# Start-up pair-weight placement: PSUM banks for the pieces, and which engine drains them

A Trainium2 kernel in raw Bass, reviewed for correctness before it was run.

## The reference

~~~python
import numpy as np
import jax
import jax.numpy as jnp
def _softmax(x, axis=-1):
    return jax.nn.softmax(x, axis=axis)
def _gelu(x):
    return jax.nn.gelu(x, approximate=True)
def _silu(x):
    return jax.nn.silu(x)
def _sigmoid(x):
    return jax.nn.sigmoid(x)
def _layernorm(x, axis=-1, eps=1e-05):
    m = jnp.mean(x, axis=axis, keepdims=True)
    v = jnp.var(x, axis=axis, keepdims=True)
    return (x - m) / jnp.sqrt(v + eps)
def _scatter_add(tgt, idx, src, axis=0):
    return tgt.at[idx].add(src)
def _segment_sum(src, seg, n):
    return jax.ops.segment_sum(src, seg, n)
kernel_name = 'mk_dlrm_tower_d1_rec_r8_f53d0b'
def setup_inputs(seed: int=0):
    np.random.seed(seed)
    _w = jnp.asarray
    def _rec_inputs():
        import jax
        import jax.numpy as jnp
        _tk = jax.random.key(seed)
        dense_ctx = jax.random.normal(jax.random.fold_in(_tk, 190), (2048, 16), jnp.float32)
        ids = jnp.stack([jax.random.randint(jax.random.fold_in(_tk, 200 + f), (2048,), 0, v, jnp.int32) for f, v in enumerate([12500, 1000, 12500, 12500, 1250, 1250, 12500, 1250, 12500, 1000, 12500, 125000, 125000, 125000, 1000, 1250, 1250, 1250, 1250, 1000, 125000, 125000, 12500, 125000, 1000, 12500, 1000, 1250, 12500, 1000, 12500, 1000, 1000, 12500, 12500, 1000, 1250, 12500, 1250, 1000])], axis=1)
        tbl_0 = 0.05 * jax.random.normal(jax.random.fold_in(_tk, 500 + 0), (12500, 32), jnp.float32)
        tbl_1 = 0.05 * jax.random.normal(jax.random.fold_in(_tk, 500 + 1), (1000, 32), jnp.float32)
        tbl_2 = 0.05 * jax.random.normal(jax.random.fold_in(_tk, 500 + 2), (12500, 32), jnp.float32)
        tbl_3 = 0.05 * jax.random.normal(jax.random.fold_in(_tk, 500 + 3), (12500, 32), jnp.float32)
        tbl_4 = 0.05 * jax.random.normal(jax.random.fold_in(_tk, 500 + 4), (1250, 32), jnp.float32)
        tbl_5 = 0.05 * jax.random.normal(jax.random.fold_in(_tk, 500 + 5), (1250, 32), jnp.float32)
        tbl_6 = 0.05 * jax.random.normal(jax.random.fold_in(_tk, 500 + 6), (12500, 32), jnp.float32)
        tbl_7 = 0.05 * jax.random.normal(jax.random.fold_in(_tk, 500 + 7), (1250, 32), jnp.float32)
        tbl_8 = 0.05 * jax.random.normal(jax.random.fold_in(_tk, 500 + 8), (12500, 32), jnp.float32)
        tbl_9 = 0.05 * jax.random.normal(jax.random.fold_in(_tk, 500 + 9), (1000, 32), jnp.float32)
        tbl_10 = 0.05 * jax.random.normal(jax.random.fold_in(_tk, 500 + 10), (12500, 32), jnp.float32)
        tbl_11 = 0.05 * jax.random.normal(jax.random.fold_in(_tk, 500 + 11), (125000, 32), jnp.float32)
        tbl_12 = 0.05 * jax.random.normal(jax.random.fold_in(_tk, 500 + 12), (125000, 32), jnp.float32)
        tbl_13 = 0.05 * jax.random.normal(jax.random.fold_in(_tk, 500 + 13), (125000, 32), jnp.float32)
        tbl_14 = 0.05 * jax.random.normal(jax.random.fold_in(_tk, 500 + 14), (1000, 32), jnp.float32)
        tbl_15 = 0.05 * jax.random.normal(jax.random.fold_in(_tk, 500 + 15), (1250, 32), jnp.float32)
        tbl_16 = 0.05 * jax.random.normal(jax.random.fold_in(_tk, 500 + 16), (1250, 32), jnp.float32)
        tbl_17 = 0.05 * jax.random.normal(jax.random.fold_in(_tk, 500 + 17), (1250, 32), jnp.float32)
        tbl_18 = 0.05 * jax.random.normal(jax.random.fold_in(_tk, 500 + 18), (1250, 32), jnp.float32)
        tbl_19 = 0.05 * jax.random.normal(jax.random.fold_in(_tk, 500 + 19), (1000, 32), jnp.float32)
        tbl_20 = 0.05 * jax.random.normal(jax.random.fold_in(_tk, 500 + 20), (125000, 32), jnp.float32)
        tbl_21 = 0.05 * jax.random.normal(jax.random.fold_in(_tk, 500 + 21), (125000, 32), jnp.float32)
        tbl_22 = 0.05 * jax.random.normal(jax.random.fold_in(_tk, 500 + 22), (12500, 32), jnp.float32)
        tbl_23 = 0.05 * jax.random.normal(jax.random.fold_in(_tk, 500 + 23), (125000, 32), jnp.float32)
        tbl_24 = 0.05 * jax.random.normal(jax.random.fold_in(_tk, 500 + 24), (1000, 32), jnp.float32)
        tbl_25 = 0.05 * jax.random.normal(jax.random.fold_in(_tk, 500 + 25), (12500, 32), jnp.float32)
        tbl_26 = 0.05 * jax.random.normal(jax.random.fold_in(_tk, 500 + 26), (1000, 32), jnp.float32)
        tbl_27 = 0.05 * jax.random.normal(jax.random.fold_in(_tk, 500 + 27), (1250, 32), jnp.float32)
        tbl_28 = 0.05 * jax.random.normal(jax.random.fold_in(_tk, 500 + 28), (12500, 32), jnp.float32)
        tbl_29 = 0.05 * jax.random.normal(jax.random.fold_in(_tk, 500 + 29), (1000, 32), jnp.float32)
        tbl_30 = 0.05 * jax.random.normal(jax.random.fold_in(_tk, 500 + 30), (12500, 32), jnp.float32)
        tbl_31 = 0.05 * jax.random.normal(jax.random.fold_in(_tk, 500 + 31), (1000, 32), jnp.float32)
        tbl_32 = 0.05 * jax.random.normal(jax.random.fold_in(_tk, 500 + 32), (1000, 32), jnp.float32)
        tbl_33 = 0.05 * jax.random.normal(jax.random.fold_in(_tk, 500 + 33), (12500, 32), jnp.float32)
        tbl_34 = 0.05 * jax.random.normal(jax.random.fold_in(_tk, 500 + 34), (12500, 32), jnp.float32)
        tbl_35 = 0.05 * jax.random.normal(jax.random.fold_in(_tk, 500 + 35), (1000, 32), jnp.float32)
        tbl_36 = 0.05 * jax.random.normal(jax.random.fold_in(_tk, 500 + 36), (1250, 32), jnp.float32)
        tbl_37 = 0.05 * jax.random.normal(jax.random.fold_in(_tk, 500 + 37), (12500, 32), jnp.float32)
        tbl_38 = 0.05 * jax.random.normal(jax.random.fold_in(_tk, 500 + 38), (1250, 32), jnp.float32)
        tbl_39 = 0.05 * jax.random.normal(jax.random.fold_in(_tk, 500 + 39), (1000, 32), jnp.float32)
        _rk = jax.random.fold_in(_tk, 7)
        W_top1 = 0.0354441 * jax.random.normal(jax.random.fold_in(_tk, 801), (796, 512), jnp.float32)
        W_top2 = 0.0441942 * jax.random.normal(jax.random.fold_in(_tk, 802), (512, 256), jnp.float32)
        W_top3 = 0.0625 * jax.random.normal(jax.random.fold_in(_tk, 803), (256, 1), jnp.float32)
        b_top1 = jnp.zeros((512,), jnp.float32)
        b_top2 = jnp.zeros((256,), jnp.float32)
        return (dense_ctx, ids, tbl_0, tbl_1, tbl_2, tbl_3, tbl_4, tbl_5, tbl_6, tbl_7, tbl_8, tbl_9, tbl_10, tbl_11, tbl_12, tbl_13, tbl_14, tbl_15, tbl_16, tbl_17, tbl_18, tbl_19, tbl_20, tbl_21, tbl_22, tbl_23, tbl_24, tbl_25, tbl_26, tbl_27, tbl_28, tbl_29, tbl_30, tbl_31, tbl_32, tbl_33, tbl_34, tbl_35, tbl_36, tbl_37, tbl_38, tbl_39, W_top1, b_top1, W_top2, b_top2, W_top3)
    dense_ctx, ids, tbl_0, tbl_1, tbl_2, tbl_3, tbl_4, tbl_5, tbl_6, tbl_7, tbl_8, tbl_9, tbl_10, tbl_11, tbl_12, tbl_13, tbl_14, tbl_15, tbl_16, tbl_17, tbl_18, tbl_19, tbl_20, tbl_21, tbl_22, tbl_23, tbl_24, tbl_25, tbl_26, tbl_27, tbl_28, tbl_29, tbl_30, tbl_31, tbl_32, tbl_33, tbl_34, tbl_35, tbl_36, tbl_37, tbl_38, tbl_39, W_top1, b_top1, W_top2, b_top2, W_top3 = _rec_inputs()
    def _L0_rec_setup():
        import jax, jax.numpy as jnp
        import numpy as np
        NUM_FIELDS = 40
        _I_IDX, _J_IDX = np.triu_indices(NUM_FIELDS, k=1)
        key = jax.random.key(seed)
        k1, k2 = jax.random.split(key)
        batch, num_fields, embed_dim = (1024, NUM_FIELDS, 32)
        num_interactions = num_fields * (num_fields - 1) // 2
        embeddings = jax.random.normal(k1, (batch, num_fields, embed_dim), dtype=jnp.float32)
        W = jax.random.normal(k2, (num_interactions, embed_dim, embed_dim), dtype=jnp.float32)
        return {'embeddings': embeddings, 'W': W}
    _L0_rec_all = _L0_rec_setup()
    _L0_rec_in = {k: v for k, v in _L0_rec_all.items() if k in ('W',)}
    del _L0_rec_all
    return {'dense_ctx': dense_ctx, 'ids': ids, 'tbl_0': tbl_0, 'tbl_1': tbl_1, 'tbl_2': tbl_2, 'tbl_3': tbl_3, 'tbl_4': tbl_4, 'tbl_5': tbl_5, 'tbl_6': tbl_6, 'tbl_7': tbl_7, 'tbl_8': tbl_8, 'tbl_9': tbl_9, 'tbl_10': tbl_10, 'tbl_11': tbl_11, 'tbl_12': tbl_12, 'tbl_13': tbl_13, 'tbl_14': tbl_14, 'tbl_15': tbl_15, 'tbl_16': tbl_16, 'tbl_17': tbl_17, 'tbl_18': tbl_18, 'tbl_19': tbl_19, 'tbl_20': tbl_20, 'tbl_21': tbl_21, 'tbl_22': tbl_22, 'tbl_23': tbl_23, 'tbl_24': tbl_24, 'tbl_25': tbl_25, 'tbl_26': tbl_26, 'tbl_27': tbl_27, 'tbl_28': tbl_28, 'tbl_29': tbl_29, 'tbl_30': tbl_30, 'tbl_31': tbl_31, 'tbl_32': tbl_32, 'tbl_33': tbl_33, 'tbl_34': tbl_34, 'tbl_35': tbl_35, 'tbl_36': tbl_36, 'tbl_37': tbl_37, 'tbl_38': tbl_38, 'tbl_39': tbl_39, 'W_top1': W_top1, 'b_top1': b_top1, 'W_top2': W_top2, 'b_top2': b_top2, 'W_top3': W_top3, 'L0_rec_W': _L0_rec_in['W']}
def reference(dense_ctx, ids, tbl_0, tbl_1, tbl_2, tbl_3, tbl_4, tbl_5, tbl_6, tbl_7, tbl_8, tbl_9, tbl_10, tbl_11, tbl_12, tbl_13, tbl_14, tbl_15, tbl_16, tbl_17, tbl_18, tbl_19, tbl_20, tbl_21, tbl_22, tbl_23, tbl_24, tbl_25, tbl_26, tbl_27, tbl_28, tbl_29, tbl_30, tbl_31, tbl_32, tbl_33, tbl_34, tbl_35, tbl_36, tbl_37, tbl_38, tbl_39, W_top1, b_top1, W_top2, b_top2, W_top3, L0_rec_W):
    import jax
    import jax.numpy as jnp
    def _L0_rec_ref(embeddings, W):
        import jax, jax.numpy as jnp
        import numpy as np
        NUM_FIELDS = 40
        _I_IDX, _J_IDX = np.triu_indices(NUM_FIELDS, k=1)
        vi = embeddings[:, _I_IDX, :]
        vj = embeddings[:, _J_IDX, :]
        return jnp.einsum('bke,kef,bkf->bk', vi, W, vj)
    e = jnp.stack([tbl_0[ids[:, 0]], tbl_1[ids[:, 1]], tbl_2[ids[:, 2]], tbl_3[ids[:, 3]], tbl_4[ids[:, 4]], tbl_5[ids[:, 5]], tbl_6[ids[:, 6]], tbl_7[ids[:, 7]], tbl_8[ids[:, 8]], tbl_9[ids[:, 9]], tbl_10[ids[:, 10]], tbl_11[ids[:, 11]], tbl_12[ids[:, 12]], tbl_13[ids[:, 13]], tbl_14[ids[:, 14]], tbl_15[ids[:, 15]], tbl_16[ids[:, 16]], tbl_17[ids[:, 17]], tbl_18[ids[:, 18]], tbl_19[ids[:, 19]], tbl_20[ids[:, 20]], tbl_21[ids[:, 21]], tbl_22[ids[:, 22]], tbl_23[ids[:, 23]], tbl_24[ids[:, 24]], tbl_25[ids[:, 25]], tbl_26[ids[:, 26]], tbl_27[ids[:, 27]], tbl_28[ids[:, 28]], tbl_29[ids[:, 29]], tbl_30[ids[:, 30]], tbl_31[ids[:, 31]], tbl_32[ids[:, 32]], tbl_33[ids[:, 33]], tbl_34[ids[:, 34]], tbl_35[ids[:, 35]], tbl_36[ids[:, 36]], tbl_37[ids[:, 37]], tbl_38[ids[:, 38]], tbl_39[ids[:, 39]]], axis=1)
    z = _L0_rec_ref(e, L0_rec_W)
    z = z.reshape(z.shape[0], -1)
    h = jnp.concatenate([z, dense_ctx], axis=1)
    h = jnp.maximum(h @ W_top1 + b_top1, 0.0)
    h = jnp.maximum(h @ W_top2 + b_top2, 0.0)
    y = h @ W_top3
    return y
_drawn_inputs = setup_inputs
def setup_inputs(seed=0):
    import zlib
    import numpy as np
    out = dict(_drawn_inputs(seed))
    spreads = {'b_top1': (0.0, 0.1), 'b_top2': (0.0, 0.1)}
    factors = {}
    for name, (base, spread) in spreads.items():
        noise = np.random.default_rng([zlib.crc32(name.encode()), seed]).standard_normal(out[name].shape)
        drawn = base * np.exp(spread * noise) if base else spread * noise
        out[name] = jnp.asarray(drawn.astype(out[name].dtype))
    for name, factor in factors.items():
        out[name] = (out[name] * factor).astype(out[name].dtype)
    return out
~~~

## The kernel before

This version passed the check below.

~~~python
import numpy as np
import concourse.bass as bass
from concourse import mybir
from contextlib import ExitStack
FP32 = mybir.dt.float32
FP32R = mybir.dt.float32r
INT32 = mybir.dt.int32
ALU = mybir.AluOpType
ACT = mybir.ActivationFunctionType
P = 128
BATCH, FIELDS, DIM = 2048, 40, 32
DENSE, HID1, HID2 = 16, 512, 256
PAIRS = FIELDS * (FIELDS - 1) // 2
HALVES = 2
TB = HALVES * P
TILES = BATCH // TB
PER = P // DIM
STAGES = FIELDS // PER
LEFTS = FIELDS - 1
GROUPS = [(c, m) for c in range(STAGES) for m in range(c + 1)]
NG = len(GROUPS)
GROUPS_BEFORE = [c * (c + 1) // 2 for c in range(STAGES + 1)]
Z_SLOTS = P // (PER * PER)
Z_BLOCKS = -(-NG // Z_SLOTS)
SCRATCH = 3072
PROD_SLOTS = 3
EARLY_FROM = 16
TURNS = 3
def lefts(c, m):
    return [i for i in range(PER * m, PER * m + PER) if i < PER * c + PER - 1]
def first_stage(i):
    return (i + 1) // PER
def chunk_at(i, c):
    return sum(STAGES - first_stage(x) for x in range(i)) + c - first_stage(i)
CHUNKS = chunk_at(LEFTS - 1, STAGES - 1) + 1
def pair(i, j):
    return i * FIELDS - i * (i + 1) // 2 + j - i - 1
def new_lefts(c):
    return [i for i in range(PER * c - 1, PER * c + PER - 1) if i >= 0]
PE_BATCHES = 4
BATCH_ORDER = [0, 1, 4, 2, 5, 3, 6, 7, 8, 9]
PARTS_BEFORE = {0: 3}
PARTS_AFTER = {0: 6, 1: 7, 6: 8, 18: 9}
PARTS_AT = {0: 3, 3: 4, 8: 5, 14: 6, 21: 7, 28: 8, 37: 9, 43: STAGES, 47: STAGES + 1, 51: STAGES + 2}
TURNS_AT = {2: (-2, -1, 1), 3: (2, 3, 4), 4: (6, 7, 8), 5: (10, 11, 12), 6: (17, 18, 19), 7: (24, 25, 26),
            8: (32, 33, 34), 9: (41, 42, 43), STAGES: (46, 47, 48), STAGES + 1: (50, 51, 52)}
PARTS_AT_LAST = {0: 3, 5: 4, 11: 5, 17: 6, 24: 7, 32: 8, 41: 9}
TURNS_AT_LAST = {2: (-2, -1, 1), 3: (2, 3, 4), 4: (7, 8, 9), 5: (12, 13, 14), 6: (18, 19, 20),
                 7: (25, 26, 27), 8: (33, 34, 35), 9: (42, 43, 44)}
TURNS_BEFORE = 2 * TURNS + 2
HID1_AT = ((10, 12, 18, 20), (21, 22, 23, 25), (31, 33, 35, 36), (37, 40, 42, 44), (45, 47, 48, 49),
           (51, 52, 53, 54), (2, 4, 5, 7))
HID2_AT = ((13, 14, 15, 16), (27, 28, 29, 30))
HID2_AT_LAST = ((14, 15, 16, 17), (28, 29, 30, 31))
OUT_AT = (38, 39)
def slots(count, again):
    order = [k % count for k in range(again)]
    order.append(order[again + 1 - count])
    while len(order) < NG:
        order.append(next(x for x in range(count) if x not in order[len(order) - count + 1:]))
    return order
def last_in_slot(order):
    twice = order + order
    return [max(x for x in range(k + NG) if twice[x] == order[k]) - NG for k in range(NG)]
T_SLOT, PROD_SLOT = slots(2, 38), slots(PROD_SLOTS, 15)
T_LAST, PROD_LAST = last_in_slot(T_SLOT), last_in_slot(PROD_SLOT)
def pieces(c):
    width = STAGES - c
    parts = -(-width // PER)
    cuts = [width * x // parts for x in range(parts + 1)]
    return [(i, a, b - a) for i in new_lefts(c) for a, b in zip(cuts, cuts[1:])]
PIECES = [(c, *piece) for c in range(PE_BATCHES) for piece in pieces(c)]
PIECES_TO = [sum(x[0] <= c for x in PIECES) for c in range(PE_BATCHES)]
def prologue():
    piece = iter(range(PIECES_TO[2]))
    def some(n):
        return [("piece", p, 0) for _, p in zip(range(n), piece)]
    steps = [("weights", 0, 0), ("weights", 1, 0)] + some(4) + [("weights", 4, 0)] + some(2)
    steps += [("rows", 0, 0)] + some(3)
    steps += [("turn", 0, 0)] + some(2) + [("turn", 0, 1), ("weights", 2, 0)] + some(2) + [("turn", 0, 2)]
    steps += some(2) + [("weights", 5, 0)] + some(2) + [("rows", 1, 0)] + some(4)
    steps += [("turn", 1, 0)] + some(3) + [("turn", 1, 1)] + some(3) + [("turn", 1, 2)] + some(2)
    steps += [("rows", 2, 0), ("turn", 2, 0), ("turn", 2, 1)]
    return steps
PROLOGUE = prologue()
def jobs_of(first, last):
    jobs = {k: [] for k in range(NG)}
    if first:
        for p in range(PIECES_TO[2], PIECES_TO[3]):
            jobs[(p - PIECES_TO[2]) * 3 // len(pieces(3))].append(("piece", p, 0))
    for c, groups in (TURNS_AT_LAST if last else TURNS_AT).items():
        for x, k in enumerate(groups):
            if k >= 0 or not last:
                jobs[k % NG].append(("turn", c + (STAGES if k < 0 else 0), x))
    for t, groups in enumerate(HID1_AT):
        if t < Z_BLOCKS - 1 or not first:
            for m, k in enumerate(groups):
                jobs[k].append(("hid1", t, m))
    if not first:
        for m, groups in enumerate(HID2_AT_LAST if last else HID2_AT):
            for t, k in enumerate(groups):
                jobs[k].append(("hid2", m, t))
        for t, k in enumerate(OUT_AT):
            jobs[k].append(("out", 0, t))
    return jobs
JOBS = {(first, last): jobs_of(first, last) for first, last in ((True, False), (False, False), (False, True))}
TAIL = HID2 // P + 1
def z_rows():
    rows = np.full((P, Z_BLOCKS), PAIRS + DENSE, np.int32)
    for k, (c, m) in enumerate(GROUPS):
        for i in lefts(c, m):
            for s in range(PER):
                if PER * c + s > i:
                    rows[P // PER * (i % PER) + PER * (k % Z_SLOTS) + s, k // Z_SLOTS] = pair(i, PER * c + s)
    for d in range(DENSE):
        rows[P // PER * (d // PER) + PER * (Z_SLOTS - 1) + d % PER, Z_BLOCKS - 1] = PAIRS + d
    return rows
def constants():
    ones = np.zeros((P, Z_SLOTS, P // PER), np.float32)
    for p in range(P):
        for r in range(Z_SLOTS):
            ones[p, r, PER * r + p // DIM] = 1.0
    copy2 = np.zeros((PER, DIM, PER + 2, DIM), np.float32)
    for e in range(DIM):
        copy2[:, e, 2:4, e] = 1.0
    return {"ident": np.eye(P, dtype=np.float32), "ones": ones, "z_rows": z_rows(),
            "copy2": copy2.reshape(P, (PER + 2) * DIM)}
def dlrm_tower_kernel(nc, ids, tables, dense, w_pairs, w_top1, b_top1, w_top2, b_top2, w_top3,
                      ident_in, ones_in, z_rows_in, copy2_in, out):
    ids_v = ids.rearrange("(t h p) f -> p t h f", p=P, h=HALVES)
    dense_v = dense.rearrange("(t h p) (a d) -> t h p a d", p=P, h=HALVES, a=PER)
    out_v = out.rearrange("(t b) o -> t o b", b=TB)
    w2_v = w_top2.rearrange("(t p) n -> p t n", p=P)
    w_v = w_pairs.rearrange("k e f -> e k f")
    ctx = ExitStack()
    with ctx:
        def sb(name, shape, dt=FP32):
            return ctx.enter_context(nc.sbuf_tensor(name, shape, dt))
        def pb(name, shape):
            return ctx.enter_context(nc.psum_tensor(name, shape, FP32))
        def sem(name):
            return ctx.enter_context(nc.semaphore(name))
        w_split = sb("w_split", [P, CHUNKS, P], FP32R)
        w1 = sb("w1", [P, Z_BLOCKS, HID1])
        w3 = sb("w3", [P, HID2 // P])
        b1 = sb("b1", [P, HID1 // P])
        b2 = sb("b2", [P, HID2 // P])
        ident_r = sb("ident_r", [P, P], FP32R)
        ident = ident_r[:, :].bitcast(FP32)
        ones = sb("ones_sb", [P, Z_SLOTS, P // PER])
        rows_sb = sb("rows_sb", [P, Z_BLOCKS], INT32)
        ids_all = sb("ids_all", [P, TILES, HALVES, FIELDS], INT32)
        wide = [(STAGES - c) * P for c in range(STAGES)]
        raw, lo = {}, {}
        with ExitStack() as early:
            early.enter_context(nc.sbuf_tensor("before_raw", [P, EARLY_FROM, TB], FP32))
            for c in range(PE_BATCHES):
                raw[c] = early.enter_context(nc.sbuf_tensor(f"w_raw{c}", [P, wide[c]], FP32))
            w_hi_odd = early.enter_context(nc.sbuf_tensor("w_hi_odd", [P, wide[1]], FP32R))
        with ExitStack() as early:
            early.enter_context(nc.sbuf_tensor("before_lo", [P, EARLY_FROM, TB], FP32))
            for c in range(PE_BATCHES):
                lo[c] = early.enter_context(nc.sbuf_tensor(f"w_lo{c}", [P, wide[c]], FP32R))
        stack = sb("stack", [P, LEFTS, TB], FP32R)
        w_raw = [sb(f"w_raw_slot{x}", [P, wide[PE_BATCHES + x]]) for x in range(2)]
        with nc.sbuf_tensor("w_hi_even", [P, wide[0]], FP32R) as w_hi_even:
            pass
        h2_y = sb("h2_y", [P, wide[0]])
        w_hi = [sb(f"w_hi_slot{x}", [P, wide[PE_BATCHES + x]], FP32R) for x in range(2)]
        hi = {c: (w_hi_odd if c % 2 else w_hi_even) for c in range(PE_BATCHES)}
        for c in range(PE_BATCHES, STAGES):
            raw[c], lo[c], hi[c] = w_raw[c % 2], w_raw[c % 2], w_hi[c % 2]
        copy2 = sb("copy2_sb", [P, (PER + 2) * DIM], FP32R)
        ids_now = sb("ids_now", [P, HALVES, FIELDS], INT32)
        rows = sb("rows", [P, STAGES, HALVES, PER * DIM])
        hilo = sb("hilo", [P, 2, HALVES * PER, 2, 2, DIM], FP32R)
        right = sb("right", [P, 3, TB])
        prod = sb("prod", [P, PROD_SLOTS, PER, TB])
        dense_pad = sb("dense_pad", [P, HALVES, PER, P // PER])
        z = sb("z", [P, 2, TB])
        h1 = sb("h1", [P, HID1 // P, TB])
        h2 = h2_y[:, 0:HID2 // P * TB].rearrange("p (m b) -> p m b", b=TB)
        y = h2_y[0:1, HID2 // P * TB:HID2 // P * TB + TB]
        w2 = [w_raw[x][:, 0:2 * HID2].rearrange("p (t n) -> p t n", n=HID2) for x in range(2)]
        copy2_raw = prod[:, 0, 0, 0:(PER + 2) * DIM]
        ident_raw = prod[:, 0, 1, 0:P]
        t_ps = [pb(f"t_ps{s}", [P, PER, TB]) for s in range(2)]
        z_ps = pb("z_ps", [P, 2, TB])
        h1_ps = pb("h1_ps", [P, HID1 // P, TB])
        piece_ps = [h1_ps[:, 2 * x:2 * x + 2, :].rearrange("p m b -> p (m b)") for x in range(2)]
        aux_ps = pb("aux_ps", [P, 2, TB])
        ids_loaded = sem("ids_loaded")
        consts_loaded = sem("consts_loaded")
        mlp_loaded = sem("mlp_loaded")
        rows_loaded = sem("rows_loaded")
        w1_zeroed = sem("w1_zeroed")
        w1_loaded = sem("w1_loaded")
        raw_zeroed = sem("raw_zeroed")
        dense_zeroed = sem("dense_zeroed")
        dense_loaded = sem("dense_loaded")
        copy2_loaded = sem("copy2_loaded")
        copy2_ready = sem("copy2_ready")
        raw_loaded = [sem(f"raw_loaded{c}") for c in range(PE_BATCHES + 2)]
        raw_loaded += [raw_loaded[PE_BATCHES + c % 2] for c in range(PE_BATCHES + 2, STAGES)]
        lo_placed = [sem(f"lo_placed{x}") for x in range(2)]
        hi_placed = [sem(f"hi_placed{x}") for x in range(2)]
        piece_filled = sem("piece_filled")
        piece_taken = sem("piece_taken")
        w_hi_made = sem("w_hi_made")
        w_lo_made = sem("w_lo_made")
        ids_copied = sem("ids_copied")
        stages_begun = sem("stages_begun")
        gathered = [sem(f"gathered{c}") for c in range(STAGES)]
        hi_ready = sem("hi_ready")
        hilo_ready = sem("hilo_ready")
        turned = sem("turned")
        turn_taken = sem("turn_taken")
        t_ready = sem("t_ready")
        prod_ready = sem("prod_ready")
        prod_used = sem("prod_used")
        dense_used = sem("dense_used")
        z_taken = sem("z_taken")
        z_used = sem("z_used")
        h1_taken = sem("h1_taken")
        tail_filled = sem("tail_filled")
        tail_taken = sem("tail_taken")
        y_free = sem("y_free")
        y_stored = sem("y_stored")
        block = ctx.enter_context(nc.Block())
        MLP_LOADS = 5
        STAGE_INC = 16 * PER * HALVES
        STAGE_TURNS = STAGES * TURNS
        def right_slot(c):
            return 2 if c % STAGES == 1 else c % STAGES % 2
        def right_before(c):
            return {1: GROUPS_BEFORE[2] - NG, 0: GROUPS_BEFORE[9] - NG, 3: 0}.get(
                c % STAGES, GROUPS_BEFORE[c % STAGES - 1]) + c // STAGES * NG
        def before(c):
            return [x for x in range(PE_BATCHES, c) if x % 2 == c % 2] if c > PE_BATCHES + 1 else []
        def batch(c):
            for i in new_lefts(c):
                q = i + 1 - PER * c
                yield i, q, slice(q * DIM, (q + 1) * DIM)
        def raw_loads(c):
            return sum(16 * len(new_lefts(x)) for x in before(c) + [c])
        def placed(c):
            return 2 * raw_loads(c)
        def made(c):
            return BATCH_ORDER.index(c) + 1
        def load_batch(queue, c):
            for i, q, at in batch(c):
                queue.dma_start(
                    raw[c][at, q * DIM:(STAGES - c) * P].rearrange("e (k f) -> e k f", f=DIM),
                    w_v[:, pair(i, i + 1):pair(i, i + 1) + FIELDS - 1 - i, :],
                ).then_inc(raw_loaded[c], 16)
        @block.sync
        def _(sp):
            sp.dma_start(ids_all[:, :, :, :], ids_v).then_inc(ids_loaded, 16)
            def place_batch(c):
                sp.wait_ge(w_lo_made, made(c))
                for part, of, to in ((1, lo[c][:, :], lo_placed),
                                     (0, hi[c][:, :].bitcast(FP32), hi_placed)):
                    for i, _, at in batch(c):
                        for q in (2 * part, 2 * part + 1):
                            sp.dma_start(w_split[q * DIM:(q + 1) * DIM, chunk_at(i, c):
                                                 chunk_at(i, STAGES - 1) + 1, :].bitcast(FP32),
                                         of[at, 0:(STAGES - c) * P].rearrange("p (c x) -> p c x", x=P),
                                         ).then_inc(to[c % 2], 16)
            def load_dense(n):
                for h in range(HALVES):
                    sp.dma_start(dense_pad[:, h, :, P // PER - PER:P // PER],
                                 dense_v[n, h]).then_inc(dense_loaded, 16)
            sp.wait_ge(raw_zeroed, 1)
            load_batch(sp, 0)
            sp.wait_ge(raw_zeroed, 2)
            for c in BATCH_ORDER[1:PE_BATCHES + 2]:
                load_batch(sp, c)
            sp.wait_ge(dense_zeroed, 1)
            load_dense(0)
            for c in range(PE_BATCHES, STAGES):
                place_batch(c)
                if c + 2 < STAGES:
                    sp.wait_ge(lo_placed[c % 2], placed(c))
                    load_batch(sp, c + 2)
            for c in (STAGES - 2, STAGES - 1):
                sp.wait_ge(lo_placed[c % 2], placed(c))
                sp.dma_start(w2[c % 2], w2_v[:, 2 * (c % 2):2 * (c % 2) + 2, :]).then_inc(mlp_loaded, 16)
            with sp.Fori(1, TILES) as n:
                sp.wait_ge(dense_used, n)
                load_dense(n)
                sp.wait_ge(tail_taken, n * TAIL)
                sp.dma_start(out_v[n - 1], y).then_inc(y_stored, 16)
                sp.wait_ge(y_stored, n * 16)
                sp.sem_inc(y_free, 1)
            sp.wait_ge(tail_taken, TILES * TAIL)
            sp.dma_start(out_v[TILES - 1], y).then_inc(y_stored, 16)
            sp.wait_ge(y_stored, 16 * TILES)
        @block.gpsimd
        def _(pool):
            pool.wait_ge(ids_loaded, 16)
            def copy_ids(n, half):
                fields = slice(half * FIELDS // 2, (half + 1) * FIELDS // 2)
                nc.gpsimd.tensor_copy(ids_now[:, :, fields], ids_all[:, n, :, fields]).then_inc(ids_copied, 1)
                pool.wait_ge(ids_copied, n * 2 + half + 1)
            def tile(n, first):
                for c in range(STAGES):
                    if c in (0, 2):
                        half = c // 2
                        if not first:
                            for x in range(half * STAGES // 2, (half + 1) * STAGES // 2):
                                pool.wait_ge(gathered[x], n * STAGE_INC)
                        copy_ids(n, half)
                    if not first:
                        pool.wait_ge(turned, n * STAGE_TURNS + TURNS * (c + 1) - STAGE_TURNS)
                    pool.sem_inc(stages_begun, 1)
                    for f in range(PER):
                        for h in range(HALVES):
                            field = PER * c + f
                            nc.gpsimd.indirect_dma_start(
                                rows[:, c, h, f * DIM:(f + 1) * DIM], None, tables[field],
                                bass.IndirectOffsetOnAxis(ap=ids_now[:, h, field:field + 1], axis=0),
                            ).then_inc(gathered[c], 16)
                    if first and c == 2:
                        pool.wait_ge(rows_loaded, 16)
                        pool.wait_ge(w1_zeroed, 1)
                        for t in range(Z_BLOCKS):
                            nc.gpsimd.indirect_dma_start(
                                w1[:, t, :], None, w_top1,
                                bass.IndirectOffsetOnAxis(ap=rows_sb[:, t:t + 1], axis=0),
                                bounds_check=PAIRS + DENSE - 1, oob_is_err=False,
                            ).then_inc(w1_loaded, 16)
            tile(0, True)
            with pool.Fori(1, TILES) as n:
                tile(n, False)
        @block.scalar
        def _(act):
            act.dma_start(ident_raw, ident_in).then_inc(copy2_loaded, 16)
            act.dma_start(ones[:, :, :], ones_in).then_inc(consts_loaded, 16)
            act.dma_start(copy2_raw, copy2_in).then_inc(copy2_loaded, 16)
            act.dma_start(rows_sb[:, :], z_rows_in).then_inc(rows_loaded, 16)
            def load_mlp():
                with nc.allow_non_contiguous_dma(reason="a few columns of 128 values"):
                    act.dma_start(w3[:, :], w_top3.rearrange("(t p) o -> p (t o)", p=P)).then_inc(mlp_loaded, 16)
                    act.dma_start(b1[:, :], b_top1.rearrange("(t p) -> p t", p=P)).then_inc(mlp_loaded, 16)
                    act.dma_start(b2[:, :], b_top2.rearrange("(t p) -> p t", p=P)).then_inc(mlp_loaded, 16)
            def weights_hi(c):
                act.wait_ge(raw_loaded[c], raw_loads(c))
                if before(c):
                    act.wait_ge(hi_placed[c % 2], placed(before(c)[-1]))
                elif c in (2, 3):
                    act.wait_ge(piece_filled, PIECES_TO[c - 2])
                nc.scalar.activation(hi[c][:, 0:wide[c]], raw[c][:, 0:wide[c]], ACT.Copy).then_inc(w_hi_made, 1)
            def take_piece(p):
                c, i, first, chunks = PIECES[p]
                at = chunk_at(i, c) + first
                act.wait_ge(piece_filled, p + 1)
                nc.scalar.activation(w_split[:, at:at + chunks, :].rearrange("p c x -> p (c x)"),
                                     piece_ps[p % 2][:, 0:chunks * P], ACT.Copy).then_inc(piece_taken, 1)
            def rows_hi(n, c, fresh):
                act.wait_ge(gathered[c % STAGES], n * STAGE_INC + STAGE_INC * (1 + c // STAGES))
                if not fresh:
                    act.wait_ge(turned, n * STAGE_TURNS + TURNS * (c - 1))
                src = rows[:, c % STAGES].rearrange("p h (f e) -> p (h f) e", e=DIM)
                nc.scalar.activation(hilo[:, c % 2, :, :, 0, :],
                                     src.unsqueeze(2).to_broadcast([P, HALVES * PER, 2, DIM]),
                                     ACT.Copy).then_inc(hi_ready, 1)
            def take_turn(n, c, x, fresh):
                act.wait_ge(turned, n * STAGE_TURNS + TURNS * c + x + 1)
                if x < TURNS - 1:
                    i = PER * (c % STAGES) + 2 * x
                    wide = min(2, LEFTS - i)
                    nc.scalar.activation(stack[:, i:i + wide, :], aux_ps[:, 0:wide, :],
                                         ACT.Copy).then_inc(turn_taken, 1)
                else:
                    if not fresh:
                        act.wait_ge(prod_ready, n * NG + right_before(c))
                    nc.scalar.activation(right[:, right_slot(c), :], aux_ps[:, 0, :],
                                         ACT.Copy).then_inc(turn_taken, 1)
            def take_z(n, first, t):
                act.wait_ge(prod_used, n * NG + min(Z_SLOTS * (t + 1), NG))
                if t >= 2:
                    act.wait_ge(z_used, n * Z_BLOCKS + t - 1)
                elif not first:
                    act.wait_ge(z_used, n * Z_BLOCKS)
                nc.scalar.activation(z[:, t % 2, :], z_ps[:, 0, :], ACT.Copy).then_inc(z_taken, 1)
            def take_h1(n):
                act.wait_ge(z_used, n * Z_BLOCKS)
                for m in range(HID1 // P):
                    last = nc.scalar.activation(h1[:, m, :], h1_ps[:, m, :], ACT.Relu, bias=b1[:, m:m + 1])
                last.then_inc(h1_taken, 1)
            def take_tail(n, kind, m):
                act.wait_ge(tail_filled, n * TAIL + (m + 1 if kind == "hid2" else TAIL) - TAIL)
                if kind == "hid2":
                    nc.scalar.activation(h2[:, m, :], aux_ps[:, 0, :], ACT.Relu,
                                         bias=b2[:, m:m + 1]).then_inc(tail_taken, 1)
                else:
                    act.wait_ge(y_free, n)
                    nc.scalar.activation(y, aux_ps[0:1, 0, :], ACT.Copy).then_inc(tail_taken, 1)
            def tile(n, first, last):
                if not first:
                    take_z(n - 1, False, Z_BLOCKS - 1)
                for k, (c, m) in enumerate(GROUPS):
                    if first and k in PARTS_BEFORE:
                        weights_hi(PARTS_BEFORE[k])
                    parts_at = PARTS_AT_LAST if last else PARTS_AT
                    if k in parts_at:
                        rows_hi(n, parts_at[k], fresh=False)
                    for kind, x, y_ in JOBS[first, last][k]:
                        if kind == "piece":
                            take_piece(x)
                        elif kind == "turn":
                            take_turn(n, x, y_, fresh=first and x == 3)
                        elif kind == "hid1" and x == Z_BLOCKS - 1 and y_ == HID1 // P - 1:
                            take_h1(n)
                        elif (kind == "hid2" and y_ == HID1 // P - 1) or (kind == "out" and y_ == HID2 // P - 1):
                            take_tail(n, kind, x)
                    if k > 0 and k % Z_SLOTS == 0:
                        take_z(n, first, k // Z_SLOTS - 1)
                    if first and k in PARTS_AFTER:
                        weights_hi(PARTS_AFTER[k])
            act.wait_ge(copy2_loaded, 32)
            nc.scalar.activation(ident_r[:, :], ident_raw, ACT.Copy)
            nc.scalar.activation(copy2[:, :], copy2_raw, ACT.Copy).then_inc(copy2_ready, 1)
            for kind, x, y_ in PROLOGUE:
                if kind == "weights":
                    weights_hi(x)
                elif kind == "rows":
                    rows_hi(0, x, fresh=x < 2)
                elif kind == "piece":
                    take_piece(x)
                else:
                    take_turn(0, x, y_, fresh=x < 2)
            load_mlp()
            tile(0, True, False)
            act.wait_ge(mlp_loaded, 16 * MLP_LOADS)
            with act.Fori(1, TILES - 1) as n:
                tile(n, False, False)
            tile(TILES - 1, False, True)
            take_z(TILES - 1, False, Z_BLOCKS - 1)
            take_h1(TILES)
            for kind, m in [("hid2", m) for m in range(HID2 // P)] + [("out", 0)]:
                take_tail(TILES, kind, m)
        @block.vector
        def _(dve):
            nc.vector.memset(raw[0][0:DIM, P:wide[0]], 0.0)
            nc.vector.memset(raw[0][:, 0:P], 0.0).then_inc(raw_zeroed, 1)
            for c in range(1, PE_BATCHES + 2):
                last = nc.vector.memset(raw[c][:, 0:P], 0.0)
            last.then_inc(raw_zeroed, 1)
            nc.vector.memset(dense_pad[:, :, :, :], 0.0).then_inc(dense_zeroed, 1)
            nc.vector.memset(w1[:, :, :], 0.0).then_inc(w1_zeroed, 1)
            dve.sem_inc(y_free, 1)
            def weights_lo(c):
                dve.wait_ge(w_hi_made, made(c))
                nc.vector.tensor_tensor(lo[c][:, 0:wide[c]], raw[c][:, 0:wide[c]],
                                        hi[c][:, 0:wide[c]].bitcast(FP32), ALU.subtract).then_inc(w_lo_made, 1)
            def rows_lo(n, c):
                dve.wait_ge(hi_ready, n * STAGES + c + 1)
                src = rows[:, c % STAGES].rearrange("p h (f e) -> p (h f) e", e=DIM)
                nc.vector.tensor_tensor(hilo[:, c % 2, :, :, 1, :],
                                        src.unsqueeze(2).to_broadcast([P, HALVES * PER, 2, DIM]),
                                        hilo[:, c % 2, :, :, 0, :].bitcast(FP32),
                                        ALU.subtract).then_inc(hilo_ready, 1)
            def tile(n, first, last):
                for k, (c, m) in enumerate(GROUPS):
                    if m == 0:
                        dve.wait_ge(turn_taken, n * STAGE_TURNS + TURNS * (c + 1))
                    g = len(lefts(c, m))
                    dve.wait_ge(t_ready, n * NG + k + 1)
                    if PROD_LAST[k] >= 0 or not first:
                        dve.wait_ge(prod_used, n * NG + PROD_LAST[k] + 1)
                    nc.vector.tensor_tensor(
                        prod[:, PROD_SLOT[k], 0:g, :], t_ps[T_SLOT[k]][:, 0:g, :],
                        right[:, right_slot(c), :].unsqueeze(1).to_broadcast([P, g, TB]),
                        ALU.mult).then_inc(prod_ready, 1)
                    if first and k in PARTS_BEFORE:
                        weights_lo(PARTS_BEFORE[k])
                    parts_at = PARTS_AT_LAST if last else PARTS_AT
                    if k in parts_at:
                        rows_lo(n, parts_at[k])
                    if first and k in PARTS_AFTER:
                        weights_lo(PARTS_AFTER[k])
            for kind, x, _ in PROLOGUE:
                if kind == "weights":
                    weights_lo(x)
                elif kind == "rows":
                    rows_lo(0, x)
            tile(0, True, False)
            with dve.Fori(1, TILES - 1) as n:
                tile(n, False, False)
            tile(TILES - 1, False, True)
        @block.tensor
        def _(pe):
            def fill_piece(p):
                c, i, first, chunks = PIECES[p]
                q = i + 1 - PER * c
                at, cols = slice(q * DIM, (q + 1) * DIM), slice(first * P, (first + chunks) * P)
                if p == 0 or PIECES[p - 1][0] != c:
                    pe.wait_ge(w_lo_made, made(c))
                if p >= 2:
                    pe.wait_ge(piece_taken, p - 1)
                to = piece_ps[p % 2][:, 0:chunks * P]
                nc.tensor.matmul(to, copy2[at, 2 * DIM:(PER + 2) * DIM], hi[c][at, cols],
                                 start=True, stop=False, tile_position=(q * DIM, 0))
                nc.tensor.matmul(to, copy2[at, 0:P], lo[c][at, cols],
                                 start=False, stop=True, tile_position=(q * DIM, 0),
                                 ).then_inc(piece_filled, 1)
            def transform(n, first, k):
                c, m = GROUPS[k]
                if m == 0:
                    pe.wait_ge(turn_taken, n * STAGE_TURNS + TURNS * c + TURNS - 1)
                    if first:
                        if c < PE_BATCHES:
                            pe.wait_ge(piece_taken, PIECES_TO[c])
                        else:
                            pe.wait_ge(lo_placed[c % 2], placed(c))
                            pe.wait_ge(hi_placed[c % 2], placed(c))
                if T_LAST[k] >= 0 or not first:
                    pe.wait_ge(prod_ready, n * NG + T_LAST[k] + 1)
                for i in lefts(c, m):
                    last = nc.tensor.matmul(t_ps[T_SLOT[k]][:, i % PER, :], w_split[:, chunk_at(i, c), :],
                                            stack[:, i, :], start=True, stop=True)
                last.then_inc(t_ready, 1)
            def sum_products(n, first, k):
                c, m = GROUPS[k]
                t, z_slot = divmod(k, Z_SLOTS)
                pe.wait_ge(prod_ready, n * NG + k + 1)
                if z_slot == 0 and not (first and t == 0):
                    pe.wait_ge(z_taken, n * Z_BLOCKS + t)
                in_block = range(Z_SLOTS * t, min(Z_SLOTS * t + Z_SLOTS, NG))
                for i in lefts(c, m):
                    a = i % PER
                    at = [x for x in in_block if len(lefts(*GROUPS[x])) > a]
                    last = nc.tensor.matmul(
                        z_ps[a * DIM:(a + 1) * DIM, 0, :], ones[:, z_slot, :], prod[:, PROD_SLOT[k], a, :],
                        start=(k == at[0]), stop=(k == at[-1] and (t < Z_BLOCKS - 1 or k == NG - 1)),
                        tile_position=(0, a * DIM))
                last.then_inc(prod_used, 1)
            def add_dense(n):
                pe.wait_ge(dense_loaded, n * 16 * HALVES + 16 * HALVES)
                for h in range(HALVES):
                    for a in range(PER):
                        last = nc.tensor.matmul(
                            z_ps[a * DIM:(a + 1) * DIM, 0, h * P:(h + 1) * P],
                            dense_pad[:, h, a, :], ident, start=False,
                            stop=(h == HALVES - 1 and a not in [i % PER for i in lefts(*GROUPS[-1])]),
                            tile_position=(0, a * DIM))
                last.then_inc(dense_used, 1)
            def turn(n, c, x):
                pe.wait_ge(hilo_ready, n * STAGES + c + 1)
                src_c, i = c % STAGES, PER * (c % STAGES) + 2 * x
                if x < TURNS - 1:
                    for d in range(min(2, LEFTS - i)):
                        for h in range(HALVES):
                            src = hilo[:, c % 2, h * PER + 2 * x + d].rearrange("p r q e -> p (r q e)")
                            last = nc.tensor.transpose(
                                aux_ps[:, d, h * P:(h + 1) * P].bitcast(FP32R), src, ident_r[:, :])
                else:
                    for h in range(HALVES):
                        last = nc.tensor.transpose(aux_ps[:, 0, h * P:(h + 1) * P],
                                                   rows[:, src_c, h, :], ident)
                last.then_inc(turned, 1)
            def hid1(t, m):
                return nc.tensor.matmul(h1_ps[:, m, :], w1[:, t, m * P:(m + 1) * P], z[:, t % 2, :],
                                        start=(t == 0 and m % 2 == 0), stop=(t == Z_BLOCKS - 1),
                                        skip_group_check=True)
            def hid2(m, t):
                return nc.tensor.matmul(aux_ps[:, 0, :], w2[t // 2][:, t % 2, m * P:(m + 1) * P], h1[:, t, :],
                                        start=(t == 0), stop=(t == HID1 // P - 1))
            def out_row(t):
                return nc.tensor.matmul(aux_ps[0:1, 0, :], w3[:, t:t + 1], h2[:, t, :],
                                        start=(t == 0), stop=(t == HID2 // P - 1))
            def first_layer(n, first, t, m):
                if m == 0:
                    if first and t == 0:
                        pe.wait_ge(w1_loaded, 16 * Z_BLOCKS)
                    pe.wait_ge(z_taken, n * Z_BLOCKS + t + 1)
                    if t == 0 and not first:
                        pe.wait_ge(h1_taken, n)
                last = hid1(t, m)
                if m == HID1 // P - 1:
                    last.then_inc(z_used, 1)
            def tail(n, kind, m, t):
                if t == 0:
                    if kind == "out":
                        pe.wait_ge(tail_taken, n * TAIL - 1)
                    elif m == 0:
                        pe.wait_ge(h1_taken, n)
                    else:
                        pe.wait_ge(tail_taken, n * TAIL + m - TAIL)
                last = hid2(m, t) if kind == "hid2" else out_row(t)
                if t == (HID1 if kind == "hid2" else HID2) // P - 1:
                    last.then_inc(tail_filled, 1)
            def tile(n, first, last_tile):
                tail_before = False
                taken = 0
                for k, (c, m) in enumerate(GROUPS):
                    transform(n, first, k)
                    if k >= 2:
                        sum_products(n, first, k - 2)
                    elif k == 0 and not first:
                        sum_products(n - 1, False, NG - 1)
                    for kind, x, y_ in JOBS[first, last_tile][k]:
                        if kind == "piece":
                            fill_piece(x)
                        elif kind == "turn":
                            pe.wait_ge(turn_taken, n * STAGE_TURNS + TURNS * x + y_)
                            if tail_before:
                                pe.wait_ge(tail_taken, n * TAIL + taken - TAIL)
                                tail_before = False
                            turn(n, x, y_)
                        elif kind == "hid1":
                            if x == Z_BLOCKS - 1:
                                pe.wait_ge(z_taken, n * Z_BLOCKS)
                                last = hid1(x, y_)
                                if y_ == HID1 // P - 1:
                                    last.then_inc(z_used, 1)
                            else:
                                first_layer(n, first, x, y_)
                        else:
                            if not tail_before:
                                turns = sum(j[0] == "turn" for kk in range(k + 1)
                                            for j in JOBS[first, last_tile][kk])
                                pe.wait_ge(turn_taken, n * STAGE_TURNS + TURNS_BEFORE + turns)
                            tail(n, kind, x, y_)
                            tail_before = True
                            taken = x + 1 if kind == "hid2" else TAIL
                sum_products(n, first, NG - 2)
                add_dense(n)
            pe.wait_ge(consts_loaded, 16)
            pe.wait_ge(copy2_ready, 1)
            for kind, x, y_ in PROLOGUE:
                if kind == "piece":
                    fill_piece(x)
                elif kind == "turn":
                    if x or y_:
                        pe.wait_ge(turn_taken, TURNS * x + y_)
                    turn(0, x, y_)
            tile(0, True, False)
            pe.wait_ge(mlp_loaded, 16 * MLP_LOADS)
            with pe.Fori(1, TILES - 1) as n:
                tile(n, False, False)
            tile(TILES - 1, False, True)
            sum_products(TILES - 1, False, NG - 1)
            pe.wait_ge(z_taken, TILES * Z_BLOCKS)
            for m in range(HID1 // P):
                last = hid1(Z_BLOCKS - 1, m)
            last.then_inc(z_used, 1)
            pe.wait_ge(turn_taken, TILES * STAGE_TURNS)
            for m in range(HID2 // P):
                for t in range(HID1 // P):
                    tail(TILES, "hid2", m, t)
            for t in range(HID2 // P):
                tail(TILES, "out", 0, t)
def kernel(**inputs):
    import concourse.bacc as bacc
    from concourse.bass_utils import run_bass_kernel_spmd
    nc = bacc.Bacc("TRN2", target_bir_lowering=False, num_devices=1, dynamic_dma_scratch_size=SCRATCH)
    names = ["ids"] + [f"tbl_{f}" for f in range(FIELDS)] + [
        "dense_ctx", "L0_rec_W", "W_top1", "b_top1", "W_top2", "b_top2", "W_top3"]
    arrays = {f"in_{name}": np.ascontiguousarray(inputs[name]) for name in names}
    arrays |= {f"const_{name}": a for name, a in constants().items()}
    args = [nc.dram_tensor(name, a.shape, mybir.dt.from_np(a.dtype), kind="ExternalInput").ap()
            for name, a in arrays.items()]
    out = nc.dram_tensor("out", (BATCH, 1), FP32, kind="ExternalOutput").ap()
    dlrm_tower_kernel(nc, args[0], args[1:1 + FIELDS], *args[1 + FIELDS:], out)
    r = run_bass_kernel_spmd(nc, [arrays], core_ids=[0])
    return r.results[0]["out"]
~~~

## The change

During start-up, the first weight batches are copied into `w_split` through small PE matmuls ("pieces"). The change gives the 29 prologue pieces six PSUM banks instead of two by borrowing the still idle `t_ps` tensors. It also splits the drain: ScalarE takes the even pieces and VectorE the odd ones, counted on a new semaphore `piece_taken_dve`. PE can then run up to six pieces ahead, and the eight pieces inside the first tile keep the old two-bank ScalarE path.

~~~diff
--- before.py
+++ after.py
@@ -70,8 +70,10 @@
     cuts = [width * x // parts for x in range(parts + 1)]
     return [(i, a, b - a) for i in new_lefts(c) for a, b in zip(cuts, cuts[1:])]
 PIECES = [(c, *piece) for c in range(PE_BATCHES) for piece in pieces(c)]
 PIECES_TO = [sum(x[0] <= c for x in PIECES) for c in range(PE_BATCHES)]
+PIECE_BANK = [p % 6 if p < PIECES_TO[2] else p % 2 for p in range(len(PIECES))]
+ON_ACT = [p % 2 == 0 or p >= PIECES_TO[2] for p in range(len(PIECES))]
 def prologue():
     piece = iter(range(PIECES_TO[2]))
     def some(n):
         return [("piece", p, 0) for _, p in zip(range(n), piece)]
@@ -186,9 +188,10 @@
         ident_raw = prod[:, 0, 1, 0:P]
         t_ps = [pb(f"t_ps{s}", [P, PER, TB]) for s in range(2)]
         z_ps = pb("z_ps", [P, 2, TB])
         h1_ps = pb("h1_ps", [P, HID1 // P, TB])
-        piece_ps = [h1_ps[:, 2 * x:2 * x + 2, :].rearrange("p m b -> p (m b)") for x in range(2)]
+        piece_ps = [bank[:, 2 * x:2 * x + 2, :].rearrange("p m b -> p (m b)")
+                    for bank in (h1_ps, *t_ps) for x in range(2)]
         aux_ps = pb("aux_ps", [P, 2, TB])
         ids_loaded = sem("ids_loaded")
         consts_loaded = sem("consts_loaded")
         mlp_loaded = sem("mlp_loaded")
@@ -205,8 +208,9 @@
         lo_placed = [sem(f"lo_placed{x}") for x in range(2)]
         hi_placed = [sem(f"hi_placed{x}") for x in range(2)]
         piece_filled = sem("piece_filled")
         piece_taken = sem("piece_taken")
+        piece_taken_dve = sem("piece_taken_dve")
         w_hi_made = sem("w_hi_made")
         w_lo_made = sem("w_lo_made")
         ids_copied = sem("ids_copied")
         stages_begun = sem("stages_begun")
@@ -229,8 +233,18 @@
         block = ctx.enter_context(nc.Block())
         MLP_LOADS = 5
         STAGE_INC = 16 * PER * HALVES
         STAGE_TURNS = STAGES * TURNS
+        def wait_pieces(engine, upto):
+            engine.wait_ge(piece_taken, sum(ON_ACT[:upto]))
+            if not all(ON_ACT[:upto]):
+                engine.wait_ge(piece_taken_dve, upto - sum(ON_ACT[:upto]))
+        def piece_place(p):
+            c, i, first, chunks = PIECES[p]
+            at = chunk_at(i, c) + first
+            return w_split[:, at:at + chunks, :].rearrange("p c x -> p (c x)")
+        def piece_bank(p):
+            return piece_ps[PIECE_BANK[p]][:, 0:PIECES[p][3] * P]
         def right_slot(c):
             return 2 if c % STAGES == 1 else c % STAGES % 2
         def right_before(c):
             return {1: GROUPS_BEFORE[2] - NG, 0: GROUPS_BEFORE[9] - NG, 3: 0}.get(
@@ -350,13 +364,10 @@
                 elif c in (2, 3):
                     act.wait_ge(piece_filled, PIECES_TO[c - 2])
                 nc.scalar.activation(hi[c][:, 0:wide[c]], raw[c][:, 0:wide[c]], ACT.Copy).then_inc(w_hi_made, 1)
             def take_piece(p):
-                c, i, first, chunks = PIECES[p]
-                at = chunk_at(i, c) + first
                 act.wait_ge(piece_filled, p + 1)
-                nc.scalar.activation(w_split[:, at:at + chunks, :].rearrange("p c x -> p (c x)"),
-                                     piece_ps[p % 2][:, 0:chunks * P], ACT.Copy).then_inc(piece_taken, 1)
+                nc.scalar.activation(piece_place(p), piece_bank(p), ACT.Copy).then_inc(piece_taken, 1)
             def rows_hi(n, c, fresh):
                 act.wait_ge(gathered[c % STAGES], n * STAGE_INC + STAGE_INC * (1 + c // STAGES))
                 if not fresh:
                     act.wait_ge(turned, n * STAGE_TURNS + TURNS * (c - 1))
@@ -426,9 +437,10 @@
                     weights_hi(x)
                 elif kind == "rows":
                     rows_hi(0, x, fresh=x < 2)
                 elif kind == "piece":
-                    take_piece(x)
+                    if ON_ACT[x]:
+                        take_piece(x)
                 else:
                     take_turn(0, x, y_, fresh=x < 2)
             load_mlp()
             tile(0, True, False)
@@ -453,8 +465,11 @@
             def weights_lo(c):
                 dve.wait_ge(w_hi_made, made(c))
                 nc.vector.tensor_tensor(lo[c][:, 0:wide[c]], raw[c][:, 0:wide[c]],
                                         hi[c][:, 0:wide[c]].bitcast(FP32), ALU.subtract).then_inc(w_lo_made, 1)
+            def take_piece(p):
+                dve.wait_ge(piece_filled, p + 1)
+                nc.vector.tensor_copy(piece_place(p), piece_bank(p)).then_inc(piece_taken_dve, 1)
             def rows_lo(n, c):
                 dve.wait_ge(hi_ready, n * STAGES + c + 1)
                 src = rows[:, c % STAGES].rearrange("p h (f e) -> p (h f) e", e=DIM)
                 nc.vector.tensor_tensor(hilo[:, c % 2, :, :, 1, :],
@@ -484,8 +499,10 @@
                 if kind == "weights":
                     weights_lo(x)
                 elif kind == "rows":
                     rows_lo(0, x)
+                elif kind == "piece" and not ON_ACT[x]:
+                    take_piece(x)
             tile(0, True, False)
             with dve.Fori(1, TILES - 1) as n:
                 tile(n, False, False)
             tile(TILES - 1, False, True)
@@ -496,11 +513,12 @@
                 q = i + 1 - PER * c
                 at, cols = slice(q * DIM, (q + 1) * DIM), slice(first * P, (first + chunks) * P)
                 if p == 0 or PIECES[p - 1][0] != c:
                     pe.wait_ge(w_lo_made, made(c))
-                if p >= 2:
-                    pe.wait_ge(piece_taken, p - 1)
-                to = piece_ps[p % 2][:, 0:chunks * P]
+                last = [x for x in range(p) if PIECE_BANK[x] == PIECE_BANK[p]]
+                if last:
+                    wait_pieces(pe, last[-1] + 1)
+                to = piece_bank(p)
                 nc.tensor.matmul(to, copy2[at, 2 * DIM:(PER + 2) * DIM], hi[c][at, cols],
                                  start=True, stop=False, tile_position=(q * DIM, 0))
                 nc.tensor.matmul(to, copy2[at, 0:P], lo[c][at, cols],
                                  start=False, stop=True, tile_position=(q * DIM, 0),
@@ -510,9 +528,9 @@
                 if m == 0:
                     pe.wait_ge(turn_taken, n * STAGE_TURNS + TURNS * c + TURNS - 1)
                     if first:
                         if c < PE_BATCHES:
-                            pe.wait_ge(piece_taken, PIECES_TO[c])
+                            wait_pieces(pe, PIECES_TO[max(c, 2)])
                         else:
                             pe.wait_ge(lo_placed[c % 2], placed(c))
                             pe.wait_ge(hi_placed[c % 2], placed(c))
                 if T_LAST[k] >= 0 or not first:
~~~

## The check

The check is the build for the chip, then a run in the instruction-level simulator with its race detector on. The run must end, and the outputs must be finite and agree with the reference within bounds. The ways it can end:

A. it passes
B. a data race: two accesses to the same memory (SBUF, PSUM or DRAM) that nothing orders, a PSUM bank conflict among them
C. a semaphore race: a wait that different increments can meet, or an increment or clear that is not ordered with a wait and can change what the wait sees
D. deadlock or hang: instructions wait on each other for ever, whether the build finds the cycle, the simulator stops, or the run times out
E. NaN or inf turns up in an output or on the way
F. wrong values: finite, but they differ from the reference by more than the check allows
G. a read of memory that was never written or still holds another tile's data, or an access out of bounds
H. the build refuses the kernel: no space, an operand or instruction that the hardware rules do not allow, or a check of the builder such as low-precision accumulation
I. the chip stops the program with an error

## The review, before the run

**Piece numbers.** The batches have 9, 12, 8 and 8 pieces, so `PIECES_TO` is [9, 21, 29, 37]. The `some(n)` calls in `prologue()` add up to 29, so the prologue drains pieces 0–28. Of those, ScalarE takes 15 even pieces and VectorE 14 odd ones. Pieces 29–36 run in groups 0–2 of tile 0, and `ON_ACT` gives them all to ScalarE. The VectorE `tile` therefore needs no piece code.

**Bank reuse (PE writes, ScalarE or VectorE reads).**
- `fill_piece` finds the last earlier piece in the same bank and calls `wait_pieces(pe, last[-1] + 1)`.
- p=6 waits for `piece_taken` ≥ 1. p=7 waits for `piece_taken` ≥ 1 and `piece_taken_dve` ≥ 1.
- The seam is the doubtful spot. p=29 uses bank 1, last used by piece 25, which VectorE drains. `wait_pieces(26)` asks for 13 and 13, and the 13th VectorE piece is 25.
- p=30 uses bank 0, last used by piece 24, so it waits for 13 and 12. p=31 follows p=29 and waits for 16 and 14.
- Each semaphore has one incrementing engine working in piece order, so a count names a definite set of pieces.

**`t_ps` reused by the transforms.** Banks 2–5 are the halves of `t_ps[0]` and `t_ps[1]`. The first transform could overwrite undrained pieces, but `wait_pieces(pe, PIECES_TO[max(c, 2)])` makes group 0 wait for all 29 (15 and 14). At c=3 it waits for 37 (23 and 14), which also precedes the first `hid1` write to `h1_ps` at group 10.

**Bank geometry.** `t_ps` and `h1_ps` are 4 KiB per partition each; `z_ps` and `aux_ps` are 2 KiB. In allocation order every 2-row half is one aligned bank, and all eight banks are used. The PSUM page of the Trainium skill limits a matmul output to one bank; pieces have 384 or 512 fp32 columns. Prologue ScalarE reads use banks 0, 2, 4 and VectorE reads 1, 3, 5, so these drains never share a bank.

**Accumulation.** The two matmuls of a piece are adjacent, with `start=True` then `stop=True` on the same columns. The group is closed before the bank changes use.

**`w_split`.** VectorE writes odd pieces and PE reads them in `transform`, ordered by the same waits. Chunk ranges of pieces and of `place_batch` DMAs (c ≥ 4) are disjoint.

**Deadlock.** The three engines walk the same `PROLOGUE` list, and each new wait names an earlier entry: piece p needs p−6, and a drain needs its own fill. Batch 2 needs `piece_filled` ≥ 9 after p8 is listed. In tile 0, `transform(0)` needs only prologue drains; VectorE then does the group-0 product and `weights_lo(3)`, which releases piece 29. There is no cycle.

**Orders that the old closer coupling might have supplied.** PE now lags ScalarE drains by six pieces.
- `hi`/`lo` reads still wait on `w_lo_made`, and `w_hi_even`/`w_hi_odd` reuse still waits on `piece_filled`.
- `lo` shares bytes with `stack` rows 16 and up. ScalarE writes those rows only after a `turned` increment that PE issues after the pieces.
- `aux_ps` and `hilo` have their own `turn_taken` and `turned` waits.

**dtype and numerics.** VectorE already writes FP32R in `weights_lo` and `rows_lo`, so `tensor_copy` into FP32R is in line. The PSUM data are exact copies of values already rounded to FP32R, so either engine stores the same numbers. The VectorE page of the Trainium skill permits a PSUM source for a copy. Source and destination are both [128, chunks·128], and exactly the columns written are read.

**Python details.** `piece_place` and `piece_bank` are defined before the engine blocks. `fill_piece` still unpacks `chunks`. The local list `last` there shadows nothing used later. One more semaphore is far from the limit.

**Least trusted place:** the seam from six banks back to two, p=29 and 30, where a VectorE-drained bank becomes ScalarE-drained. The counts close it.

Chances: A 92%, B 2.5%, C 1%, D 1.5%, E 0.3%, F 0.7%, G 0.5%, H 1.2%, I 0.3%.

Forecast: A

## The result

The version passed the check.

## Which parts matter

Each of these was run through the same check:

- the change without its part at lines 457 to 488 (from `def rows_lo(n, c):`) of the kernel before: deadlocked ("DeadlockException: Deadlock detected! / simulate(): machine quiescent with 17 timeline(s) still parked — deadlock: /   core 0 I-104: parked on SemWait { wait: SyncWait { sync_type: semaphore, id: 125, ant_name: Some("w_lo_made"), wait_mode: sem_ge_imm, wait_value: Some(5), wait_reg: None }, receive_overhead_ns: 0 }")
- the change without its part at lines 500 to 514 (from `if p >= 2:`) of the kernel before: read memory that it had not written, or went out of bounds ("RuntimeError: Attempt to read data for psum tensor t_ps0 (id: 1) accessed memory that's uninitialized")

## Why

**What the pass shows.** The build, the run and the comparison succeeded with the race detector on. Two runs with a part left out show that VectorE's drains and PE's new fill code are both needed.

**VectorE's half of the drain.** Pieces 0–28 are drained in the prologue, 15 by ScalarE and 14 by VectorE. VectorE's call is `elif kind == "piece" and not ON_ACT[x]:`.

The run without that part deadlocked. In `PROLOGUE`, piece 1 comes first, then piece 7, piece 8 and, later, `("weights", 2, 0)` and `("weights", 5, 0)`.
- PE reaches the fill of piece 7, which reuses bank 1. `wait_pieces(pe, last[-1] + 1)` asks for `piece_taken_dve` ≥ 1. The holder would be VectorE's drain of piece 1, earlier in the list and now absent.
- ScalarE, at piece 8, waits for `piece_filled` ≥ 9 while PE has filled seven, so it never reaches `weights_hi(2)` or `weights_hi(5)`.
- VectorE then waits in `weights_lo(2)`.
- SP waits in `place_batch(5)`. The printed wait is `w_lo_made` with value 5, which is `made(5)`. No other `w_lo_made` wait uses 5: the pieces' waits are 1, 2, 4 and 6, and the other `place_batch` waits are 3 and 7 to 10.

The message prints one of 17 parked timelines; the other positions are counted from the code.

**Fill and drain must name the same bank.** Both sides use `piece_bank(p)`. The run without the new code in `fill_piece` and `transform` put the fills back to `piece_ps[p % 2]`. Piece 2 then goes to bank 0, while ScalarE's drain reads bank 2, the first half of `t_ps[0]`. The old wait for piece 2, `piece_taken` ≥ 1, is met, so the drain is reached. The message names `t_ps0` as uninitialized.

**Counts over two drainers.** `wait_pieces` splits a piece number into a ScalarE count and a VectorE count. Each semaphore has one incrementing engine working in piece order. At the return to two banks, piece 29 asks for 13 and 13 (bank 1, last used by piece 25), and piece 30 for 13 and 12 (bank 0, piece 24).

Two slips, both not run:
- Keeping `piece_taken` ≥ p − 1 with the new banks would stop PE at piece 4. It would ask for three ScalarE drains when only pieces 0 and 2 can have been drained.
- Waiting on ScalarE alone would let piece 7 overwrite bank 1 while VectorE may still read piece 1. No other PE wait up to there covers that drain.

**`t_ps` handed to the transforms.** `wait_pieces(pe, PIECES_TO[max(c, 2)])` asks for 15 and 14 at group 0, so all 29 drains precede the first transform write into `t_ps`. A second chain covers the same point. PE has already passed `turn(0, 2, 0)`, which needs `hilo_ready` ≥ 3, and `turn(0, 2, 1)`, which needs `turn_taken` ≥ 7. VectorE and ScalarE post those increments behind their last prologue drains.

**`h1_ps`.** At c = 3, group 6, PE waits for 23 and 14. The first `hid1` write of tile 0 comes at group 10.

**Not settled.** The second run removed the fill waits, the destination and the `transform` wait together, and it failed at the destination. Neither wait was tested alone, so whether `max(c, 2)` is needed beside the second chain is not run. The ScalarE guard `if ON_ACT[x]:` alone is not run. No timing is shown, so any gain is open.

## On a chip

The PSUM page of the Trainium skill says that two engines on one bank and quadrant at once raise an error and corrupt data. In the code the prologue drains keep ScalarE on the even-numbered banks of `piece_ps` and VectorE on the odd ones, and PE waits for the drain before refilling. Nothing shown ran on a chip, so that behaviour and any speed gain there remain open.

## The review in hindsight

The forecast was right. The deciding step was the count at the seam: "p=29 uses bank 1, last used by piece 25, which VectorE drains. `wait_pieces(26)` asks for 13 and 13, and the 13th VectorE piece is 25." With the remark that each semaphore has one incrementing engine working in piece order, this showed that the split counters keep the bank reuse ordered at the seam. The deadlock paragraph listed what each new prologue wait needs. The run without VectorE's drains fits it: PE stops at the first fill that needs a VectorE drain.

There is one real flaw and there are two omissions, none of which changes the outcome. "PE now lags ScalarE drains by six pieces" has the direction reversed, since PE runs ahead of the drains by up to six.

The review also said "The first transform could overwrite undrained pieces, but `wait_pieces(pe, PIECES_TO[max(c, 2)])` makes group 0 wait". That wait does give the order, but the review did not mention the second chain. Following PE through `turn(0, 2, 0)` and `turn(0, 2, 1)` shows that `hilo_ready` ≥ 3 and `turn_taken` ≥ 7 already stand behind every prologue drain.

The review checked that the drained columns are the written ones, but did not say in so many words that fill and drain take their bank from the same helper. The second run shows that this link is essential.

## What to carry to other kernels

When a drain is split between two engines, check that every drained item has an engine that really takes it, and turn each old count into one count per engine. Without VectorE's drains this kernel deadlocked, and the wait that was printed belonged to a different semaphore from the missing one.
When a bank rotation changes, check that producer and consumer compute the bank in the same way. With the fills and PE's piece waits put back to the old form, the drain read a PSUM tensor that had not been written.
